# Placeholder GpSimd instruction in the closing blocks of the routed-expert gather and scatter loop

A Trainium2 kernel in raw Bass, reviewed for correctness before it was run.

## The reference

~~~python
import numpy as np
import jax
import jax.numpy as jnp
def _softmax(x, axis=-1):
    return jax.nn.softmax(x, axis=axis)
def _gelu(x):
    return jax.nn.gelu(x, approximate=True)
def _silu(x):
    return jax.nn.silu(x)
def _sigmoid(x):
    return jax.nn.sigmoid(x)
def _layernorm(x, axis=-1, eps=1e-05):
    m = jnp.mean(x, axis=axis, keepdims=True)
    v = jnp.var(x, axis=axis, keepdims=True)
    return (x - m) / jnp.sqrt(v + eps)
def _scatter_add(tgt, idx, src, axis=0):
    return tgt.at[idx].add(src)
def _segment_sum(src, seg, n):
    return jax.ops.segment_sum(src, seg, n)
kernel_name = 'mk_perceiver_d1_seqx_r2_e1df64'
def setup_inputs(seed: int=0):
    np.random.seed(seed)
    _w = jnp.asarray
    def _rec_inputs():
        import jax
        import jax.numpy as jnp
        _rk = jax.random.key(seed)
        x = 7.22e-05 + 1 * jax.random.normal(jax.random.fold_in(_rk, 1), (32, 64, 512), jnp.float32)
        _lenS = 64 - jax.random.randint(jax.random.fold_in(_rk, 7), (32,), 0, max(1, 64 // 4) + 1, jnp.int32)
        _lenS2 = 512 - jax.random.randint(jax.random.fold_in(_rk, 8), (32,), 0, max(1, 512 // 4) + 1, jnp.int32)
        _ctx_1024P = jax.random.normal(jax.random.fold_in(_rk, 11), (32, 16, 512), jnp.float32)
        _ctx_1024c = jax.random.dirichlet(jax.random.fold_in(_rk, 511), 0.3 * jnp.ones((16,), jnp.float32), (32, 512))
        _ctx_1024t = jnp.einsum('bsk,bkd->bsd', _ctx_1024c, _ctx_1024P)
        _ctx_1024t = _ctx_1024t * jax.lax.rsqrt(jnp.mean(jnp.square(_ctx_1024t)) + 1e-12) * 0.953939
        ctx_1024 = 4.13588e-05 + 0.999923 * (_ctx_1024t + 0.3 * jax.random.normal(jax.random.fold_in(_rk, 611), (32, 512, 512), jnp.float32))
        _validS = jnp.arange(64)[None, :] < _lenS[:, None]
        _validS2 = jnp.arange(512)[None, :] < _lenS2[:, None]
        _causal = jnp.tril(jnp.ones((64, 64), dtype=bool))
        mask_BxS2_ik1 = jnp.where(jnp.broadcast_to(_validS2[:, :], (32, 512)), 1, 0).astype(jnp.int32)
        return (x, ctx_1024, mask_BxS2_ik1)
    x, ctx_1024, mask_BxS2_ik1 = _rec_inputs()
    def _L0_xattn_setup():
        import jax, jax.numpy as jnp
        import numpy as np
        import math
        B, T, EMB = (4, 1024, 512)
        PAD_TAIL = 128
        key = jax.random.key(seed)
        kq, kk, kv = jax.random.split(key, 3)
        query = jax.random.normal(kq, (B, T, EMB), dtype=jnp.float32)
        k = jax.random.normal(kk, (B, T, EMB), dtype=jnp.float32)
        value = jax.random.normal(kv, (B, T, EMB), dtype=jnp.float32)
        attention_mask = jnp.concatenate([jnp.ones((B, T - PAD_TAIL), dtype=jnp.int32), jnp.zeros((B, PAD_TAIL), dtype=jnp.int32)], axis=1)
        return {'query': query, 'key': k, 'value': value, 'attention_mask': attention_mask}
    _L0_xattn_all = _L0_xattn_setup()
    _L0_xattn_in = {k: v for k, v in _L0_xattn_all.items() if k in ()}
    del _L0_xattn_all
    def _L0_attn_setup():
        import jax, jax.numpy as jnp
        import numpy as np
        key = jax.random.key(seed)
        ks = jax.random.split(key, 7)
        B, P, D = (4, 1024, 512)
        s = 1.0 / np.sqrt(D)
        return {'x': jax.random.normal(ks[0], (B, P, D), dtype=jnp.float32), 'Wq': jax.random.normal(ks[1], (D, D), dtype=jnp.float32) * s, 'bq': jnp.zeros((D,), dtype=jnp.float32), 'Wk': jax.random.normal(ks[2], (D, D), dtype=jnp.float32) * s, 'bk': jnp.zeros((D,), dtype=jnp.float32), 'Wv': jax.random.normal(ks[3], (D, D), dtype=jnp.float32) * s, 'bv': jnp.zeros((D,), dtype=jnp.float32)}
    _L0_attn_all = _L0_attn_setup()
    _L0_attn_in = {k: v for k, v in _L0_attn_all.items() if k in ('Wq', 'bq', 'Wk', 'bk', 'Wv', 'bv')}
    del _L0_attn_all
    def _L0_ffn_setup():
        import jax, jax.numpy as jnp
        import numpy as np
        B, S, H = (1, 1024, 512)
        E, K = (16, 4)
        G, TG = (4, 2)
        I_MOE = 256
        N_SH = 2
        SCALE = 2.5
        def _mlp(x, gw, uw, dw):
            return jax.nn.silu(x @ gw.T) * (x @ uw.T) @ dw.T
        def _route(x2d, router_weight, e_bias):
            T = x2d.shape[0]
            scores = jax.nn.sigmoid(x2d @ router_weight.T)
            sc = scores + e_bias[None, :]
            group_scores = jnp.sum(jax.lax.top_k(sc.reshape(T, G, E // G), 2)[0], axis=-1)
            _, gidx = jax.lax.top_k(group_scores, TG)
            gmask = jnp.zeros((T, G), sc.dtype).at[jnp.arange(T)[:, None], gidx].set(1.0)
            smask = jnp.repeat(gmask, E // G, axis=1)
            masked = jnp.where(smask > 0, sc, 0.0)
            _, tidx = jax.lax.top_k(masked, K)
            tw = jnp.take_along_axis(scores, tidx, axis=1)
            tw = tw / (jnp.sum(tw, axis=-1, keepdims=True) + 1e-20)
            tw = tw * SCALE
            return (tidx, tw)
        def _moe_forward(hidden_states, router_weight, e_bias, gate_w, up_w, down_w, sh_gate_w, sh_up_w, sh_down_w):
            orig_shape = hidden_states.shape
            x = hidden_states.reshape(-1, H)
            T = x.shape[0]
            tidx, tw = _route(x, router_weight, e_bias)
            g = jnp.einsum('th,eih->tei', x, gate_w)
            u = jnp.einsum('th,eih->tei', x, up_w)
            h = jax.nn.silu(g) * u
            yo = jnp.einsum('tei,ehi->teh', h, down_w)
            combine = jnp.zeros((T, E), tw.dtype).at[jnp.arange(T)[:, None], tidx].add(tw)
            routed = jnp.einsum('te,teh->th', combine, yo)
            shared = _mlp(hidden_states.reshape(-1, H), sh_gate_w, sh_up_w, sh_down_w)
            return (routed + shared).reshape(orig_shape)
        key = jax.random.key(seed)
        ks = jax.random.split(key, 9)
        s = 0.02
        return {'hidden_states': jax.random.normal(ks[0], (B, S, H), jnp.float32), 'router_weight': jax.random.normal(ks[1], (E, H), jnp.float32) * s, 'e_bias': jnp.zeros((E,), jnp.float32), 'gate_w': jax.random.normal(ks[2], (E, I_MOE, H), jnp.float32) * s, 'up_w': jax.random.normal(ks[3], (E, I_MOE, H), jnp.float32) * s, 'down_w': jax.random.normal(ks[4], (E, H, I_MOE), jnp.float32) * s, 'sh_gate_w': jax.random.normal(ks[5], (N_SH * I_MOE, H), jnp.float32) * s, 'sh_up_w': jax.random.normal(ks[6], (N_SH * I_MOE, H), jnp.float32) * s, 'sh_down_w': jax.random.normal(ks[7], (H, N_SH * I_MOE), jnp.float32) * s}
    _L0_ffn_all = _L0_ffn_setup()
    _L0_ffn_in = {k: v for k, v in _L0_ffn_all.items() if k in ('router_weight', 'e_bias', 'gate_w', 'up_w', 'down_w', 'sh_gate_w', 'sh_up_w', 'sh_down_w')}
    del _L0_ffn_all
    return {'x': x, 'ctx_1024': ctx_1024, 'mask_BxS2_ik1': mask_BxS2_ik1, 'L0_attn_Wq': _L0_attn_in['Wq'], 'L0_attn_bq': _L0_attn_in['bq'], 'L0_attn_Wk': _L0_attn_in['Wk'], 'L0_attn_bk': _L0_attn_in['bk'], 'L0_attn_Wv': _L0_attn_in['Wv'], 'L0_attn_bv': _L0_attn_in['bv'], 'L0_ffn_router_weight': _L0_ffn_in['router_weight'], 'L0_ffn_e_bias': _L0_ffn_in['e_bias'], 'L0_ffn_gate_w': _L0_ffn_in['gate_w'], 'L0_ffn_up_w': _L0_ffn_in['up_w'], 'L0_ffn_down_w': _L0_ffn_in['down_w'], 'L0_ffn_sh_gate_w': _L0_ffn_in['sh_gate_w'], 'L0_ffn_sh_up_w': _L0_ffn_in['sh_up_w'], 'L0_ffn_sh_down_w': _L0_ffn_in['sh_down_w']}
def reference(x, ctx_1024, mask_BxS2_ik1, L0_attn_Wq, L0_attn_bq, L0_attn_Wk, L0_attn_bk, L0_attn_Wv, L0_attn_bv, L0_ffn_router_weight, L0_ffn_e_bias, L0_ffn_gate_w, L0_ffn_up_w, L0_ffn_down_w, L0_ffn_sh_gate_w, L0_ffn_sh_up_w, L0_ffn_sh_down_w):
    import jax
    import jax.numpy as jnp
    def _L0_xattn_ref(query, key, value, attention_mask):
        import jax, jax.numpy as jnp
        import numpy as np
        import math
        B, T, EMB = (4, 1024, 512)
        PAD_TAIL = 128
        Bq, Tq, emb = query.shape
        Tk = key.shape[1]
        scale = 1.0 / math.sqrt(emb)
        scores = jnp.einsum('bqd,bkd->bqk', query, key) * scale
        neg_inf = jnp.float32(-jnp.inf)
        if Tq == Tk:
            causal = jnp.triu(jnp.ones((Tq, Tk), dtype=bool), k=1)
            scores = jnp.where(causal[None, :, :], neg_inf, scores)
        key_pad = (attention_mask == 0)[:, None, :]
        scores = jnp.where(key_pad, neg_inf, scores)
        attn = jax.nn.softmax(scores, axis=-1)
        out = jnp.einsum('bqk,bkd->bqd', attn, value)
        return out
    def _L0_attn_ref(x, Wq, bq, Wk, bk, Wv, bv):
        import jax, jax.numpy as jnp
        import numpy as np
        b, p, d = x.shape
        q = jnp.einsum('bpd,ed->bpe', x, Wq) + bq
        k = jnp.einsum('bpd,ed->bpe', x, Wk) + bk
        v = jnp.einsum('bpd,ed->bpe', x, Wv) + bv
        attn = jnp.einsum('bqd,bkd->bqk', q, k)
        causal = jnp.triu(jnp.ones((p, p), dtype=bool), k=1)
        attn = jnp.where(causal, -jnp.inf, attn)
        attn = attn / jnp.sqrt(jnp.asarray(d, dtype=attn.dtype))
        scores = jax.nn.softmax(attn, axis=-1)
        return jnp.einsum('bqk,bkd->bqd', scores, v)
    def _L0_ffn_ref(hidden_states, router_weight, e_bias, gate_w, up_w, down_w, sh_gate_w, sh_up_w, sh_down_w):
        import jax, jax.numpy as jnp
        import numpy as np
        B, S, H = (1, 1024, 512)
        E, K = (16, 4)
        G, TG = (4, 2)
        I_MOE = 256
        N_SH = 2
        SCALE = 2.5
        def _mlp(x, gw, uw, dw):
            return jax.nn.silu(x @ gw.T) * (x @ uw.T) @ dw.T
        def _route(x2d, router_weight, e_bias):
            T = x2d.shape[0]
            scores = jax.nn.sigmoid(x2d @ router_weight.T)
            sc = scores + e_bias[None, :]
            group_scores = jnp.sum(jax.lax.top_k(sc.reshape(T, G, E // G), 2)[0], axis=-1)
            _, gidx = jax.lax.top_k(group_scores, TG)
            gmask = jnp.zeros((T, G), sc.dtype).at[jnp.arange(T)[:, None], gidx].set(1.0)
            smask = jnp.repeat(gmask, E // G, axis=1)
            masked = jnp.where(smask > 0, sc, 0.0)
            _, tidx = jax.lax.top_k(masked, K)
            tw = jnp.take_along_axis(scores, tidx, axis=1)
            tw = tw / (jnp.sum(tw, axis=-1, keepdims=True) + 1e-20)
            tw = tw * SCALE
            return (tidx, tw)
        def _moe_forward(hidden_states, router_weight, e_bias, gate_w, up_w, down_w, sh_gate_w, sh_up_w, sh_down_w):
            orig_shape = hidden_states.shape
            x = hidden_states.reshape(-1, H)
            T = x.shape[0]
            tidx, tw = _route(x, router_weight, e_bias)
            g = jnp.einsum('th,eih->tei', x, gate_w)
            u = jnp.einsum('th,eih->tei', x, up_w)
            h = jax.nn.silu(g) * u
            yo = jnp.einsum('tei,ehi->teh', h, down_w)
            combine = jnp.zeros((T, E), tw.dtype).at[jnp.arange(T)[:, None], tidx].add(tw)
            routed = jnp.einsum('te,teh->th', combine, yo)
            shared = _mlp(hidden_states.reshape(-1, H), sh_gate_w, sh_up_w, sh_down_w)
            return (routed + shared).reshape(orig_shape)
        return _moe_forward(hidden_states, router_weight, e_bias, gate_w, up_w, down_w, sh_gate_w, sh_up_w, sh_down_w)
    x = x + _L0_xattn_ref(_layernorm(x, axis=-1), ctx_1024, ctx_1024, mask_BxS2_ik1)
    x = x + _L0_attn_ref(_layernorm(x, axis=-1), L0_attn_Wq, L0_attn_bq, L0_attn_Wk, L0_attn_bk, L0_attn_Wv, L0_attn_bv)
    x = x + _L0_ffn_ref(_layernorm(x, axis=-1), L0_ffn_router_weight, L0_ffn_e_bias, L0_ffn_gate_w, L0_ffn_up_w, L0_ffn_down_w, L0_ffn_sh_gate_w, L0_ffn_sh_up_w, L0_ffn_sh_down_w)
    return x
_drawn_inputs = setup_inputs
def setup_inputs(seed=0):
    import zlib
    import numpy as np
    out = dict(_drawn_inputs(seed))
    spreads = {'L0_attn_bq': (0.0, 0.484),
     'L0_attn_bk': (0.0, 0.8),
     'L0_attn_bv': (0.0, 0.1),
     'L0_ffn_e_bias': (0.0, 0.1)}
    factors = {}
    for name, (base, spread) in spreads.items():
        noise = np.random.default_rng([zlib.crc32(name.encode()), seed]).standard_normal(out[name].shape)
        drawn = base * np.exp(spread * noise) if base else spread * noise
        out[name] = jnp.asarray(drawn.astype(out[name].dtype))
    for name, factor in factors.items():
        out[name] = (out[name] * factor).astype(out[name].dtype)
    return out
~~~

## The kernel before

This version passed the check below.

Parts that the change does not touch are left out, as marked.

~~~python
import numpy as np
import concourse.bass as bass
from concourse import mybir
from contextlib import ExitStack
ALU = mybir.AluOpType
ACT = mybir.ActivationFunctionType
AX = mybir.AxisListType
F32 = mybir.dt.float32
F32R = mybir.dt.float32r
I32 = mybir.dt.int32
P = 128
NEG = -1e30
EPS = 1e-5
def perceiver_block(nc, x, ctx, ctxT, mask, WT, bqkv, rwT, ebias, ew, shw, out):
    B, TQ, D = x.shape
    TK = mask.shape[1]
    NT = B * TQ // P
    DC = D // P
    KC = TK // P
    SCALE = float(D) ** -0.5
    xf = x.rearrange("b q d -> (b q) d").rearrange("(t p) d -> p t d", p=P)
    E = rwT.shape[1]
    G, TG, K = 4, 2, 4
    EG = E // G
    WSCALE = 2.5
    I = ew.shape[2] // (3 * DC) // (D // DC // P) // P * P if False else 256
    IC = I // P
    GU = DC * 2 * I
    WE = GU + IC * D
    NROW = NT * P
    NB = (NROW * K + E * (P - 1)) // P
    NB += NB % 2
    NSH = shw.shape[0]
    XG = 4
    CH = 3
    SLOTS = 4
    WC = WE // CH
    outf = out[0:NROW, :].rearrange("(t p) d -> t p d", p=P)
    with ExitStack() as es:
        def sb(name, shape, dt=F32, st=es):
            return st.enter_context(nc.sbuf_tensor(name, shape, dt))
        def psum(name, shape=(P, 512)):
            return es.enter_context(nc.psum_tensor(name, list(shape), F32))
        def sem(name):
            return es.enter_context(nc.semaphore(name))
        xn3_dram = nc.dram_tensor("xn3_dram", [NROW + P, D], F32, kind="Internal").ap()
        list_dram = nc.dram_tensor("list_dram", [P * NB, 2], I32, kind="Internal").ap()
        xT3_dram = nc.dram_tensor("xT3_dram", [NT, P, D], F32, kind="Internal").ap()
        acc = sb("acc", [P, NT, D])
        rank_all = sb("rank_all", [P, NT, E])
        tw_all = sb("tw_all", [P, NT, E])
        sel_all = sb("sel_all", [P, NT, E])
        ebias_sb = sb("ebias_sb", [P, E])
        lower = sb("lower", [P, E, E])
        tri = sb("tri", [P, P])
        ones = sb("ones", [P, P])
        zero_row = sb("zero_row", [P, D])
        list_init = sb("list_init", [P, NB, 2], I32)
        en = sb("en", [P, E])
        den = sb("den", [P, E])
        sig = sb("sig", [P, E])
        sc = sb("sc", [P, E])
        pairs = sb("pairs", [P, G, 6])
        gs = sb("gs", [P, G])
        ggt = sb("ggt", [P, G, G])
        geq = sb("geq", [P, G, G])
        grank = sb("grank", [P, G])
        gmask = sb("gmask", [P, G])
        masked = sb("masked", [P, E])
        egt = sb("egt", [P, E, E])
        eeq = sb("eeq", [P, E, E])
        tw_raw = sb("tw_raw", [P, E])
        tw_sum = sb("tw_sum", [P, 1])
        tw_den = sb("tw_den", [P, 1])
        tw_inv = sb("tw_inv", [P, 1])
        ident = sb("ident", [P, P])
        rw_sb = sb("rw_sb", [P, DC, 16])
        raw = sb("raw", [P, 2, WE])
        w_raw = raw[:].rearrange("p s (a) -> p (s a)").rearrange("p (n c d) -> p n c d", n=3, c=DC)
        p1 = ExitStack()
        bias_sb = sb("bias_sb", [P, 3, D], st=p1)
        qkv = sb("qkv", [P, 3, D], st=p1)
        xn3 = sb("xn3", [P, D], st=p1)
        xT3 = sb("xT3", [P, DC, P], st=p1)
        qT = sb("qT", [P, DC, P], st=p1)
        kT = sb("kT", [P, DC, P], st=p1)
        sq_junk = sb("sq_junk", [P, D], st=p1)
        xn2 = sb("xn2", [P, D], st=p1)
        w_lo = sb("w_lo", [P, 3, DC, D], F32R, st=p1)
        ctxT_sb = sb("ctxT_sb", [P, 2, DC, TK], st=p1)
        ctx_sb = sb("ctx_sb", [P, 2, KC, D], st=p1)
        w_hi = sb("w_hi", [P, 3, DC, D], F32R, st=p1)
        s1 = sb("s1", [P, TK], st=p1)
        prob1 = sb("prob1", [P, TK], st=p1)
        prob1T = sb("prob1T", [P, KC, P], st=p1)
        mask_sb = sb("mask_sb", [P, TK], I32, st=p1)
        mask_bias = sb("mask_bias", [P, TK], st=p1)
        xT1 = sb("xT1", [P, DC, P], st=p1)
        xn1 = sb("xn1", [P, D], st=p1)
        xT2h = sb("xT2h", [P, DC, P], F32R, st=p1)
        xT2l = sb("xT2l", [P, DC, P], F32R, st=p1)
        causal = sb("causal", [P, P], st=p1)
        s2 = sb("s2", [P, P], st=p1)
        prob2 = sb("prob2", [P, P], st=p1)
        prob2T = sb("prob2T", [P, P], st=p1)
        rowsum = [sb(f"rowsum{n}", [P, 1], st=p1) for n in range(3)]
        nmean = [sb(f"nmean{n}", [P, 1], st=p1) for n in range(3)]
        veps = [sb(f"veps{n}", [P, 1], st=p1) for n in range(3)]
        rstd = [sb(f"rstd{n}", [P, 1], st=p1) for n in range(3)]
        sumsq = [sb(f"sumsq{n}", [P, 1], st=p1) for n in range(3)]
        minus_half = sb("minus_half", [P, 1], st=p1)
        nmax1 = sb("nmax1", [P, 1], st=p1)
        rsum1 = sb("rsum1", [P, 1], st=p1)
        rinv1 = sb("rinv1", [P, 1], st=p1)
        nmax2 = sb("nmax2", [P, 1], st=p1)
        rsum2 = sb("rsum2", [P, 1], st=p1)
        rinv2 = sb("rinv2", [P, 1], st=p1)
        psA = psum("psA")
        psS = psum("psS")
        psO = psum("psO")
        psQ = psum("psQ")
        psR = psum("psR")
        psB = psum("psB")
        psS2 = psum("psS2")
        psO2 = psum("psO2")
        p1.close()
        p2 = es
        wts = sb("wts", [P, SLOTS, 2, WE], F32R)
        sh_hi, sh_lo = [[wts[:, SLOTS - NSH + n, part] for n in range(NSH)] for part in range(2)]
        xh, xl = [None] * 2, [None] * 2
        xg = [None] * XG
        xh[1], xl[1] = sb("xh1", [P, DC, P], F32R), sb("xl1", [P, DC, P], F32R)
        xg[0], xg[1] = sb("xg0", [P, D]), sb("xg1", [P, D])
        xraw = sb("xraw", [P, 2, D])
        xh[0], xl[0] = sb("xh0", [P, DC, P], F32R), sb("xl0", [P, DC, P], F32R)
        sgate = sb("sgate", [P, I])
        hbuf = sb("hbuf", [P, I])
        hh = sb("hh", [P, IC, P], F32R)
        hl = sb("hl", [P, IC, P], F32R)
        xg[2], xg[3] = sb("xg2", [P, D]), sb("xg3", [P, D])
        run = [sb(f"run{q}", [P, NT, E]) for q in range(2)]
        pos = sb("pos", [P, NT, E])
        nb_cmp = sb("nb_cmp", [P, E, E])
        iota_m = sb("iota_m", [P, E])
        nblk = sb("nblk", [P, E])
        first_blk = sb("first_blk", [P, E])
        end_blk = sb("end_blk", [P, E])
        iota_b = sb("iota_b", [P, NB])
        be_cmp = sb("be_cmp", [P, NB, E])
        be = sb("be", [P, NB + 1])
        spl = sb("spl", [P, 3, NB])
        be_i = sb("be_i", [P, NB], I32)
        more_f = sb("more_f", [P, 1])
        more_i = sb("more_i", [P, 1], I32)
        more_groups = sb("more_groups", [P, 1], I32)
        split_f = sb("split_f", [P, NB])
        split_at = sb("split_at", [P, NB], I32)
        two = sb("two", [P, NB // 2 - 1])
        split_three = sb("split_three", [P, NB // 2 - 1], I32)
        five = [sb(f"five{q}", [P, NB // XG - 1]) for q in range(2)]
        experts_of = sb("experts_of", [P, NB // XG - 1], I32)
        pick = sb("pick", [P, NT, E])
        slot_f = sb("slot_f", [P, K, NT])
        slot_i = sb("slot_i", [P, NT, K], I32)
        slot_b = sb("slot_b", [P, NT, K], I32)
        slot_p = sb("slot_p", [P, NT, K], I32)
        addr = sb("addr", [P, NT, K], I32)
        entry = sb("entry", [P, NT, K, 2], I32)
        addr_st = [sb(f"addr_st{q}", [P, K], I32) for q in range(2)]
        entry_st = [sb(f"entry_st{q}", [P, K, 2], I32) for q in range(2)]
        yb = [sb(f"yb{q}", [P, D]) for q in range(2)]
        idxg = [sb(f"idxg{q}", [P, 1], I32) for q in range(XG)]
        idxs = [sb(f"idxs{q}", [P, 1], I32) for q in range(2)]
        idx_spare = sb("idx_spare", [P, 1], I32)
        list_sb = sb("list_sb", [P, NB, 2], I32)
        psX, psH = psA, psB
        psGU = [psQ, psR]
        psY = [psO, psO2]
        RT_GROUPS, RT_RANKS, RT = 14, 20, 24
        SPLIT_TILES = 4
        F_ADDR = 39
        F_TABLE = F_ADDR + 19
        SURE = NROW * K // P // XG - 1
        rw_loaded = sem("rw_loaded")
        x_loaded = sem("x_loaded")
        mask_loaded = sem("mask_loaded")
        ctxT_loaded = sem("ctxT_loaded")
        ctx_loaded = sem("ctx_loaded")
        wv_loaded = sem("wv_loaded")
        wq_loaded = sem("wq_loaded")
        wk_loaded = sem("wk_loaded")
        bias_loaded = sem("bias_loaded")
        xn3_stored = sem("xn3_stored")
        xT3_stored = sem("xT3_stored")
        out_stored = sem("out_stored")
        consts = sem("consts")
        ident_ready = sem("ident_ready")
        w_hi_ready = sem("w_hi_ready")
        w_lo_ready = sem("w_lo_ready")
        maskb_ready = sem("maskb_ready")
        s1_ready = sem("s1_ready")
        nmax1_ready = sem("nmax1_ready")
        v_ready = sem("v_ready")
        q_ready = sem("q_ready")
        k_ready = sem("k_ready")
        x1_ready = sem("x1_ready")
        xn1_ready = sem("xn1_ready")
        xn2_ready = sem("xn2_ready")
        s2_ready = sem("s2_ready")
        nmax2_ready = sem("nmax2_ready")
        x2_ready = sem("x2_ready")
        xn3_ready = sem("xn3_ready")
        xT2l_ready = sem("xT2l_ready")
        en_ready = sem("en_ready")
        route_step = sem("route_step")
        f_step = sem("f_step")
        rinv1_ready = sem("rinv1_ready")
        rinv2_ready = sem("rinv2_ready")
        sum1 = sem("sum1")
        mean1 = sem("mean1")
        mean2 = sem("mean2")
        mean3 = sem("mean3")
        sq1 = sem("sq1")
        sq2 = sem("sq2")
        sq3 = sem("sq3")
        veps1 = sem("veps1")
        veps2 = sem("veps2")
        veps3 = sem("veps3")
        rstd1 = sem("rstd1")
        rstd2 = sem("rstd2")
        rstd3 = sem("rstd3")
        p1_ready = sem("p1_ready")
        p1T_ready = sem("p1T_ready")
        qT_ready = sem("qT_ready")
        kT_ready = sem("kT_ready")
        p2_ready = sem("p2_ready")
        xT1_ready = sem("xT1_ready")
        p2T_ready = sem("p2T_ready")
        xT2h_ready = sem("xT2h_ready")
        xT3_ready = sem("xT3_ready")
        S1_done = sem("S1_done")
        v_done = sem("v_done")
        q_done = sem("q_done")
        k_done = sem("k_done")
        p1T_done = sem("p1T_done")
        qT_done = sem("qT_done")
        kT_done = sem("kT_done")
        O1_done = sem("O1_done")
        S2_done = sem("S2_done")
        xT1_done = sem("xT1_done")
        p2T_done = sem("p2T_done")
        O2_done = sem("O2_done")
        xT2_done = sem("xT2_done")
        xT3_done = sem("xT3_done")
        logits_done = sem("logits_done")
        ebias_loaded = sem("ebias_loaded")
        dummy_stored = sem("dummy_stored")
        list_inited = sem("list_inited")
        raw_loaded = sem("raw_loaded")
        xraw_loaded0 = sem("xraw_loaded0")
        xraw_loaded1 = sem("xraw_loaded1")
        sh_hi_ready = sem("sh_hi_ready")
        sh_lo_ready = sem("sh_lo_ready")
        e_hi_ready = sem("e_hi_ready")
        e_lo_ready = sem("e_lo_ready")
        c2 = sem("c2")
        prefix_done = sem("prefix_done")
        st_copied = sem("st_copied")
        scat0 = sem("scat0")
        scat1 = sem("scat1")
        list_loaded = sem("list_loaded")
        xh_ready = sem("xh_ready")
        xl_ready = sem("xl_ready")
        GU_done = sem("GU_done")
        silu_ready = sem("silu_ready")
        h_ready = sem("h_ready")
        HT_done = sem("HT_done")
        hh_ready = sem("hh_ready")
        hl_ready = sem("hl_ready")
        Y_done = sem("Y_done")
        acc_ready = sem("acc_ready")
        rxh_ready = sem("rxh_ready")
        rxl_ready = sem("rxl_ready")
        rGU_done = sem("rGU_done")
        rsilu_ready = sem("rsilu_ready")
        rh_ready = sem("rh_ready")
        rHT_done = sem("rHT_done")
        rhh_ready = sem("rhh_ready")
        rhl_ready = sem("rhl_ready")
        rY_done = sem("rY_done")
        y_ready = sem("y_ready")
        idxg_ready = sem("idxg_ready")
        idxs_ready = sem("idxs_ready")
        xg_loaded = [sem(f"xg_loaded{q}") for q in range(XG)]
        rXT_done = sem("rXT_done")
        spare_ready = sem("spare_ready")
        scattered0 = sem("scattered0")
        scattered1 = sem("scattered1")
        block = es.enter_context(nc.Block())
        def last_group(engine):
            return engine.value_load(more_groups[0:1, 0:1], min_val=0, max_val=NB // XG - 1 - SURE) + SURE
        @block.sync
        def _(sp):
            def load_mask(j):
                for h in range(2):
                    src = mask[bass.ds(2 * j + h, 1), :].to_broadcast([TQ, TK])
                    sp.dma_start(mask_sb[h * TQ:(h + 1) * TQ, :], src).then_inc(mask_loaded, 16)
            def load_ctxT(j):
                sp.dma_start(ctxT_sb[:].rearrange("p h c k -> p (h c k)"), ctxT[bass.ds(j, 1)].rearrange("o p k -> (o p) k")).then_inc(ctxT_loaded, 16)
            def load_ctx(j):
                sp.dma_start(ctx_sb[:].rearrange("p h c k -> p (h c k)"), ctx[bass.ds(j, 1)].rearrange("o p k -> (o p) k")).then_inc(ctx_loaded, 16)
            def load_x_tile(j):
                sp.dma_start(acc[:, bass.ds(j, 1), :].rearrange("p o d -> p (o d)"), xf[:, bass.ds(j, 1), :].rearrange("p o d -> p (o d)")).then_inc(x_loaded, 16)
            load_x_tile(0)
            load_mask(0)
            load_ctxT(0)
            load_ctx(0)
            sp.wait_ge(x_loaded, 16)
            load_x_tile(1)
# ... lines 320 to 333 left out
            sp.wait_ge(c2, 8)
            sp.dma_start(xn3_dram[NROW:NROW + P, :], zero_row[:]).then_inc(dummy_stored, 16)
            sp.dma_start(out[NROW:NROW + P, :], zero_row[:]).then_inc(dummy_stored, 16)
            sp.dma_start(list_dram.rearrange("(p b) w -> p b w", p=P), list_init[:]).then_inc(list_inited, 16)
            def sp_iter(i, C, nxt, nxt2, nxt3, first=False):
# ... lines 339 to 357 left out
            with sp.Fori(2, NT - 3) as i:
                sp_iter(i, True, True, True, True)
            sp_iter(NT - 3, True, True, True, False)
            sp_iter(NT - 2, True, True, False, False)
            sp.wait_ge(w_lo_ready, 3)
            for n in range(NSH):
                if n:
                    sp.wait_ge(raw_loaded, 16 * n)
                sp.dma_start(raw[:, n], shw[n]).then_inc(raw_loaded, 16)
            def load_x(t, q):
                sp.dma_start(xraw[:, q], xT3_dram[bass.ds(t, 1)].rearrange("o p d -> p (o d)")).then_inc((xraw_loaded0, xraw_loaded1)[q], 16)
            def load_expert(e):
                sp.wait_ge(sh_lo_ready, e + 1)
                sp.wait_ge(raw_loaded, 16 * (NSH + e))
                sp.dma_start(raw[:, e], ew[e]).then_inc(raw_loaded, 16)
            sp_iter(NT - 1, True, False, False, False)
            sp.wait_ge(O1_done, NT)
            sp.wait_ge(xT3_stored, 16 * (NT - 2))
            load_x(0, 0)
            load_x(1, 1)
            for i in (NT, NT + 1):
                sp_iter(i, True, False, False, False)
            sp.wait_ge(xT3_stored, 16 * NT)
            load_expert(0)
            load_expert(1)
            def sp_shared(t, q, more):
                if more:
                    sp.wait_ge(xl_ready, t + 1)
                    load_x(t + 2, q)
                sp.wait_ge(acc_ready, t + 1)
                sp.dma_start(outf[bass.ds(t, 1)].rearrange("o p d -> p (o d)"), acc[:, bass.ds(t, 1), :].rearrange("p o d -> p (o d)")).then_inc(out_stored, 16)
            with sp.Fori(0, NT // 2 - 1) as k:
                for q in range(2):
                    sp_shared(2 * k + q, q, True)
            for q in range(2):
                sp.wait_ge((scat0, scat1)[q], 16 * K * (NT // 2))
            sp.dma_start(list_sb[:], list_dram.rearrange("(p b) w -> p b w", p=P)).then_inc(list_loaded, 16)
            def load_next_expert(e):
                sp.wait_ge(raw_loaded, 16 * (e + NSH))
                sp.wait_ge(e_lo_ready, CH * (e - 1))
                sp.dma_start(raw[:, e % 2], ew[e]).then_inc(raw_loaded, 16)
            for t in (NT - 2, NT - 1):
                load_next_expert(t - NT + 4)
                sp_shared(t, t % 2, False)
            for e in range(4, E):
                load_next_expert(e)
            sp.wait_ge(out_stored, 16 * NT)
            sp.wait_ge(xn3_stored, 16 * NT)
            sp.wait_ge(dummy_stored, 32)
        @block.gpsimd
        def _(pool):
            pool.memset(minus_half[:], -0.5).then_inc(consts, 1)
            pool.memset(causal[:], 0.0).then_inc(consts, 1)
            pool.memset(ident[:], 0.0).then_inc(consts, 1)
            pool.wait_ge(consts, 3)
            pool.affine_select(out=ident[:], in_=ident[:], compare_op=ALU.not_equal, fill=1.0, base=0,
                               pattern=[[-1, P]], channel_multiplier=1).then_inc(ident_ready, 1)
            pool.affine_select(out=causal[:], in_=causal[:], compare_op=ALU.is_ge, fill=NEG, base=0,
                               pattern=[[-1, P]], channel_multiplier=1).then_inc(consts, 1)
            pool.wait_ge(consts, 4)
            pool.affine_select(out=causal[:, 0:TQ], in_=causal[:, 0:TQ], compare_op=ALU.is_ge, fill=NEG, base=TQ - 1,
                               pattern=[[0, TQ]], channel_multiplier=-1).then_inc(consts, 1)
            def rstd_step(n, j):
                ve, rs = ((veps1, rstd1), (veps2, rstd2), (veps3, rstd3))[n]
                pool.wait_ge(ve, j + 1)
                pool.tensor_tensor(rstd[n][:], veps[n][:], minus_half[:], ALU.pow).then_inc(rs, 1)
            def pool_iter(i, A, B):
                if A is not None and not (A == 'last'):
                    rstd_step(0, i + 1)
                if A is not None:
                    rstd_step(1, i)
                if B:
                    rstd_step(2, i - 1)
            rstd_step(0, 0)
            pool.memset(lower[:], 0.0).then_inc(c2, 1)
            pool.memset(tri[:], 1.0).then_inc(c2, 1)
            pool.memset(ones[:], 1.0).then_inc(c2, 1)
            pool.memset(list_init[:], 0).then_inc(c2, 1)
            pool.memset(zero_row[:], 0.0).then_inc(c2, 1)
            pool.wait_ge(c2, 5)
            pool.affine_select(out=lower[:], in_=lower[:], compare_op=ALU.is_ge, fill=1.0, base=0,
                               pattern=[[-1, E], [1, E]], channel_multiplier=0).then_inc(c2, 1)
            pool.affine_select(out=tri[:], in_=tri[:], compare_op=ALU.is_gt, fill=0.0, base=0,
                               pattern=[[1, P]], channel_multiplier=-1).then_inc(c2, 1)
            pool.iota(list_init[:, :, 0], pattern=[[0, NB]], base=NROW, channel_multiplier=1).then_inc(c2, 1)
            pool_iter(0, 'A', False)
            with pool.Fori(1, NT - 1) as i:
                pool_iter(i, 'A', True)
            pool_iter(NT - 1, 'last', True)
            pool_iter(NT, None, True)
            pool.wait_ge(xn3_stored, 16 * NT)
            pool.wait_ge(xT3_stored, 16 * NT)
            pool.wait_ge(logits_done, NT)
            pool.iota(iota_m[:], pattern=[[P, E]], base=0, channel_multiplier=0, allow_small_or_imprecise_dtypes=True).then_inc(c2, 1)
            pool.iota(iota_b[:], pattern=[[1, NB]], base=0, channel_multiplier=0, allow_small_or_imprecise_dtypes=True).then_inc(c2, 1)
            pool.iota(entry[:, :, :, 0], pattern=[[P, NT], [0, K]], base=0, channel_multiplier=1).then_inc(c2, 1)
            pool.wait_ge(list_inited, 16)
            pool.wait_ge(f_step, F_ADDR)
            def list_copy(t, q, wait):
                if wait:
                    pool.wait_ge((scat0, scat1)[q], 16 * K * (t // 2) if type(t) is int else 8 * K * (t - q))
                pool.tensor_copy(addr_st[q][:], addr[:, bass.ds(t, 1), :].rearrange("p o k -> p (o k)")).then_inc(st_copied, 1)
                pool.tensor_copy(entry_st[q][:].rearrange("p k w -> p (k w)").bitcast(F32), entry[:, bass.ds(t, 1)].rearrange("p o k w -> p (o k w)").bitcast(F32)).then_inc(st_copied, 1)
            def list_scatter(t, q):
                for r in range(K):
                    pool.indirect_dma_start(out=list_dram, out_offset=bass.IndirectOffsetOnAxis(ap=addr_st[q][:, r:r + 1], axis=0),
                                            in_=entry_st[q][:, r, :], in_offset=None).then_inc((scat0, scat1)[q], 16)
            list_copy(0, 0, False)
            pool.wait_ge(st_copied, 2)
            list_copy(1, 1, False)
            list_scatter(0, 0)
            with pool.Fori(1, NT // 2) as k:
                for q in range(2):
                    t = 2 * k - 1 + q
                    pool.wait_ge(st_copied, 2 * t + 2)
                    list_copy(t + 1, q, True)
                    list_scatter(t, 1 - q)
            pool.wait_ge(st_copied, 2 * NT)
            list_scatter(NT - 1, 1)
            def sc_sem(q):
                return (scattered0, scattered1)[q]
            def index(dst, b, done):
                pool.tensor_copy(dst[:], list_sb[:, bass.ds(b, 1), 0]).then_inc(done, 1)
            def gather(g):
                pool.indirect_dma_start(out=xg[g][:], out_offset=None, in_=xn3_dram,
                                        in_offset=bass.IndirectOffsetOnAxis(ap=idxg[g][:, 0:1], axis=0)).then_inc(xg_loaded[g], 16)
            def scatter(q):
                pool.indirect_dma_start(out=out, out_offset=bass.IndirectOffsetOnAxis(ap=idxs[q][:, 0:1], axis=0),
                                        in_=yb[q][:], in_offset=None, compute_op=ALU.add).then_inc(sc_sem(q), 16)
            def pool_block(b, m, first=False, more=True, next_index=True):
                q, g, after = m % 2, m % XG, (m + 1) % XG
                if more:
                    pool.wait_ge(idxg_ready, b + XG + 1)
                    pool.wait_ge(rXT_done, b + 1)
                index(idxs[q], b, idxs_ready)
                if more:
                    gather(g)
                if not first:
                    pool.wait_ge(sc_sem(1 - q), 16 * ((b + 1) // 2) if type(b) is int else 8 * (b + q))
                pool.wait_ge(idxs_ready, b + 1)
                pool.wait_ge(y_ready, b + 1)
                if next_index:
                    pool.wait_ge(xg_loaded[after], 16 * ((b + 1) // XG + 1) if type(b) is int else (16 // XG) * (b + 1 - after) + 16)
                    index(idxg[after], b + XG + 1, idxg_ready)
                elif not first:
                    index(idx_spare, b - XG, spare_ready)
                scatter(q)
            pool.wait_ge(list_loaded, 16)
            pool.wait_ge(xn3_stored, 16 * NT)
            pool.wait_ge(dummy_stored, 32)
            for g in range(XG):
                index(idxg[g], g, idxg_ready)
            pool.wait_ge(idxg_ready, XG)
            for g in range(XG):
                gather(g)
            pool.wait_ge(xg_loaded[0], 16)
            index(idxg[0], XG, idxg_ready)
            pool.wait_ge(out_stored, 16 * NT)
            pool_block(0, 0, first=True)
            def pool_group(k):
                for m in range(XG):
                    pool_block(XG * k + 1 + m, 1 + m)
            last = last_group(pool)
            with pool.Fori(0, SURE - 1) as k:
                pool_group(k)
            with pool.Fori(SURE - 1, NB // XG - 2) as k:
                with pool.If(last - k > 1):
                    pool_group(k)
            left = 2 * XG - 1
            for r in range(left):
                pool_block(XG * last + 1 + r - XG, 1 + r, more=r + XG < left, next_index=r + XG + 1 < left)
            for q in range(2):
                pool.wait_ge(sc_sem(q), (16 * XG // 2) * last + 16 * XG // 2)
        @block.scalar
        def _(act):
            def square_step(n, j):
                mean, sq = ((mean1, sq1), (mean2, sq2), (mean3, sq3))[n]
                act.wait_ge(mean, j + 1)
                act.activation(sq_junk[:], acc[:, bass.ds(j, 1), :].rearrange("p o d -> p (o d)"), ACT.Square, bias=nmean[n][:],
                               accum_out=sumsq[n][:]).then_inc(sq, 1)
            def act_iter(i, A, B, C, nxt):
                j = i - 1
                if C:
                    act.wait_ge(xT3_done, i - 1)
                    if not (type(i) is int and i == 2):
                        act.wait_ge(xT3_stored, 16 * (i - 2))
                    act.copy(xT3[:].rearrange("p c n -> p (c n)"), psA[:]).then_inc(xT3_ready, 1)
                if A:
                    act.wait_ge(nmax1_ready, i + 1)
                    act.activation(prob1[:], s1[:], ACT.Exp, bias=nmax1[:], accum_out=rsum1[:]).then_inc(p1_ready, 1)
                if nxt:
                    square_step(0, i + 1)
                if A:
                    act.wait_ge(p1T_done, i + 1)
                    act.copy(prob1T[:].rearrange("p c n -> p (c n)"), psA[:]).then_inc(p1T_ready, 1)
                if B:
                    act.wait_ge(qT_done, j + 1)
                    act.copy(qT[:].rearrange("p c n -> p (c n)"), psB[:]).then_inc(qT_ready, 1)
                if C:
                    act.wait_ge(logits_done, i - 1)
                    if not (type(i) is int and i == 2):
                        act.wait_ge(route_step, RT * (i - 3) + 1)
                    act.activation(en[:], psS2[:, P:P + E], ACT.Exp, scale=-1.0).then_inc(en_ready, 1)
                if B:
                    act.wait_ge(kT_done, j + 1)
                    act.copy(kT[:].rearrange("p c n -> p (c n)"), psA[:]).then_inc(kT_ready, 1)
                if nxt:
                    act.wait_ge(xT1_done, i + 2)
                    act.copy(xT1[:].rearrange("p c n -> p (c n)"), psB[:]).then_inc(xT1_ready, 1)
                if B:
                    act.wait_ge(nmax2_ready, j + 1)
                    act.activation(prob2[:], s2[:], ACT.Exp, bias=nmax2[:], accum_out=rsum2[:]).then_inc(p2_ready, 1)
                if type(i) is int and i == NT:
                    silu_unit(0, 0, GU_done, silu_ready, h_ready, True)
                if type(i) is int and i == 0:
                    w_hi_part(2, wv_loaded)
                if B:
                    act.wait_ge(p2T_done, j + 1)
                    act.copy(prob2T[:], psA[:, 0:P]).then_inc(p2T_ready, 1)
                if type(i) is int and i == NT:
                    h_hi(0, HT_done, hh_ready)
                if A:
                    square_step(1, i)
                if A:
                    act.wait_ge(xT2_done, i + 1)
                    act.copy(xT2h[:].rearrange("p c n -> p (c n)"), psB[:]).then_inc(xT2h_ready, 1)
                if type(i) is int and i == 0:
                    w_hi_part(0, wq_loaded)
                    w_hi_part(1, wk_loaded)
                if B:
                    square_step(2, j)
            def w_hi_part(n, loaded):
                act.wait_ge(loaded, 16)
                act.copy(w_hi[:, n].rearrange("p c n -> p (c n)"), w_raw[:, n].rearrange("p c n -> p (c n)")).then_inc(w_hi_ready, 1)
            def x_hi(t, q):
                act.wait_ge((xraw_loaded0, xraw_loaded1)[q], 16 * (t // 2 + 1) if type(t) is int else 8 * (t - q) + 16)
                act.copy(xh[q][:].rearrange("p c n -> p (c n)"), xraw[:, q]).then_inc(xh_ready, 1)
            def silu_unit(u, q, done, ready, h_ready, first):
                act.wait_ge(done, u + 1)
                if not first:
                    act.wait_ge(h_ready, u)
                act.activation(sgate[:], psGU[q][:, 0:I], ACT.Silu).then_inc(ready, 1)
            def h_hi(u, done, ready):
                act.wait_ge(done, u + 1)
                act.copy(hh[:].rearrange("p c n -> p (c n)"), psH[:, 0:I]).then_inc(ready, 1)
            def shared_hi(n):
                if n == 0:
                    act.wait_ge(O1_done, NT)
                else:
                    act.wait_ge(k_done, NT)
                act.wait_ge(raw_loaded, 16 * (n + 1))
                act.copy(sh_hi[n], raw[:, n]).then_inc(sh_hi_ready, 1)
            def e_split_hi(part):
                e, c = divmod(part, CH)
                if e < 2:
                    act.wait_ge(raw_loaded, 16 * (NSH + 1 + e))
                    act.copy(wts[:, e, 0, c * WC:(c + 1) * WC], raw[:, e, c * WC:(c + 1) * WC]).then_inc(e_hi_ready, 1)
            square_step(0, 0)
            act.wait_ge(xT1_done, 1)
            act.copy(xT1[:].rearrange("p c n -> p (c n)"), psB[:]).then_inc(xT1_ready, 1)
            act_iter(0, True, False, False, True)
            act_iter(1, True, True, False, True)
            act_iter(2, True, True, True, True)
            with act.Fori(3, NT - 1) as i:
                act_iter(i, True, True, True, True)
            act_iter(NT - 1, True, True, True, False)
            shared_hi(0)
            x_hi(0, 0)
            act_iter(NT, False, True, True, False)
            shared_hi(1)
            act_iter(NT + 1, False, False, True, False)
            def act_shared(t, q, more, units=range(NSH), part=None):
                for h in units:
                    u = NSH * t + h
                    silu_unit(u, h, GU_done, silu_ready, h_ready, False)
                    if h == 1 and more:
                        x_hi(t + 1, 1 - q)
                    h_hi(u, HT_done, hh_ready)
                    if part is not None:
                        e_split_hi(part + h)
            act_shared(0, 0, True, units=(1,))
            act_shared(1, 1, True)
            with act.Fori(1, NT // 2 - SPLIT_TILES // 2) as k:
                for q in range(2):
                    act_shared(2 * k + q, q, True)
            for t in range(NT - SPLIT_TILES, NT):
                act_shared(t, t % 2, t + 1 < NT, part=NSH * (t - NT + SPLIT_TILES))
            def rx_hi(b, q):
                act.wait_ge(rXT_done, b + 1)
                act.copy(xh[q][:].rearrange("p c n -> p (c n)"), psX[:]).then_inc(rxh_ready, 1)
            def split_part(nxt, part):
# ... lines 649 to 1032 left out
        def _(pe):
# ... lines 1034 to 1143 left out
            def gate_up(q, qx, hi, lo, done):
                W = lambda a: (lambda c: a(slice(c * 2 * I, (c + 1) * 2 * I)))
                three(psGU[q], ((xh[qx], W(hi)), (xh[qx], W(lo)), (xl[qx], W(hi))), DC, True, True).then_inc(done, 1)
            def down(q, hi, lo, first, last):
                W = lambda a: (lambda c: a(slice(GU + c * D, GU + (c + 1) * D)))
# ... lines 1149 to 1246 left out
def layout(x, ctx_1024, mask_BxS2_ik1, L0_attn_Wq, L0_attn_bq, L0_attn_Wk, L0_attn_bk, L0_attn_Wv, L0_attn_bv,
           L0_ffn_router_weight, L0_ffn_e_bias, L0_ffn_gate_w, L0_ffn_up_w, L0_ffn_down_w, L0_ffn_sh_gate_w, L0_ffn_sh_up_w, L0_ffn_sh_down_w):
    P = 128
    B, TK, D = ctx_1024.shape
# ... lines 1251 to 1258 left out
    E, I, _ = L0_ffn_gate_w.shape
# ... lines 1260 to 1268 left out
def kernel(**inputs):
# ... lines 1270 to 1277 left out
    for name, a in laid.items():
        a = _np.ascontiguousarray(a)
        arrays[f"in_{name}_dram"] = a
        args[name] = nc.dram_tensor(f"in_{name}_dram", a.shape, _mybir.dt.from_np(a.dtype), kind="ExternalInput").ap()
    rows = shape[0] * shape[1]
    args["out"] = nc.dram_tensor("out_0_dram", (rows + P, shape[2]), _mybir.dt.float32, kind="ExternalOutput").ap()
# ... lines 1284 to 1287 left out
~~~

## The change

The last routed blocks have no further gather index to prepare, so the GpSimd stream runs a placeholder instruction there before each scatter, in the place where the other blocks copy an index. The change replaces that placeholder: it no longer copies a list entry at a run-time block number, but adds two fixed `[P, 1]` float operands into `idx_spare`. `idx_spare` becomes float32 to match, and `spare_ready` is still incremented once per placeholder. No result of the kernel depends on the value written.

~~~diff
--- before.py
+++ after.py
@@ -170,9 +170,9 @@
         entry_st = [sb(f"entry_st{q}", [P, K, 2], I32) for q in range(2)]
         yb = [sb(f"yb{q}", [P, D]) for q in range(2)]
         idxg = [sb(f"idxg{q}", [P, 1], I32) for q in range(XG)]
         idxs = [sb(f"idxs{q}", [P, 1], I32) for q in range(2)]
-        idx_spare = sb("idx_spare", [P, 1], I32)
+        idx_spare = sb("idx_spare", [P, 1])
         list_sb = sb("list_sb", [P, NB, 2], I32)
         psX, psH = psA, psB
         psGU = [psQ, psR]
         psY = [psO, psO2]
@@ -499,9 +499,9 @@
                 if next_index:
                     pool.wait_ge(xg_loaded[after], 16 * ((b + 1) // XG + 1) if type(b) is int else (16 // XG) * (b + 1 - after) + 16)
                     index(idxg[after], b + XG + 1, idxg_ready)
                 elif not first:
-                    index(idx_spare, b - XG, spare_ready)
+                    pool.tensor_tensor(idx_spare[:], zero_row[:, 0:1], minus_half[:], ALU.add).then_inc(spare_ready, 1)
                 scatter(q)
             pool.wait_ge(list_loaded, 16)
             pool.wait_ge(xn3_stored, 16 * NT)
             pool.wait_ge(dummy_stored, 32)
~~~

## The check

The check is the build for the chip, then a run in the instruction-level simulator with its race detector on. The run must end, and the outputs must be finite and agree with the reference within bounds. The ways it can end:

A. it passes
B. a data race: two accesses to the same memory (SBUF, PSUM or DRAM) that nothing orders, a PSUM bank conflict among them
C. a semaphore race: a wait that different increments can meet, or an increment or clear that is not ordered with a wait and can change what the wait sees
D. deadlock or hang: instructions wait on each other for ever, whether the build finds the cycle, the simulator stops, or the run times out
E. NaN or inf turns up in an output or on the way
F. wrong values: finite, but they differ from the reference by more than the check allows
G. a read of memory that was never written or still holds another tile's data, or an access out of bounds
H. the build refuses the kernel: no space, an operand or instruction that the hardware rules do not allow, or a check of the builder such as low-precision accumulation
I. the chip stops the program with an error

## The review, before the run

**Where the new instruction runs.** `left = 2 * XG - 1` is 7, and `next_index=r + XG + 1 < left` holds only for r = 0 and 1. The `elif not first` arm therefore runs for r = 2..6, which is five times, after the dynamic loops. The old code incremented `spare_ready` at the same five places, so semaphore totals are unchanged. No wait was added or removed, so no new cycle can form.

**Lifetime of `minus_half` (least trust).** It is allocated with `st=p1`, and `p1.close()` runs before the phase-two tensors are allocated. Those tensors take the same bytes, so by the tail `minus_half` no longer holds -0.5.

Offsets from the start of p1, per partition:
- The tensors from `bias_sb` to `prob2T` take 126976 bytes. Fifteen `[P, 1]` tensors follow, then `minus_half`.
- In phase two, `wts` to `nb_cmp` also end at 126976. Then come `iota_m` (to 127040), `nblk`, `first_blk` and `end_blk` (to 127232), `iota_b` (to 127552) and `be_cmp` (to 132672).
- With 4-byte packing `minus_half` is at 127036, the last word of `iota_m`. With 32-byte slots it is at 127456, inside `iota_b`. With 64-byte slots it falls in `be_cmp`.

The visible guards support this stack layout. For example, `shared_hi(0)` waits for `O1_done`, and its slot covers `ctxT_sb` and part of `ctx_sb`.

**Is that read a race?** All candidate bytes are routing tables built before the expert blocks. `iota_m` and `iota_b` are written once, by GpSimd itself, with increments of `c2`. The vector engine builds the addresses and block table from them. GpSimd then waits `f_step` at `F_ADDR`, and in every block waits `y_ready`, which follows the completed table. The tail read comes after `pool.wait_ge(y_ready, b + 1)`. No visible later code writes these tables, and the large buffers that are rewritten late (`xg`, `yb`, `wts`, `hh`) lie elsewhere. Part of the vector code is not shown, so this rests on the tables being built once.

**Is it an unwritten or non-finite read?** The iota tables hold small finite floats, such as 1920 in the last column of `iota_m`; `be_cmp` should hold comparison results. The sum is finite.

**Would use after close be refused?** Every p1 tensor is already used after `p1.close()`, because all engine programs are written below it. The builder evidently accepts such handles. The close also precedes every instruction, so it leaves no runtime event for the simulator. A checker that tied bytes to the name of their last writer could object; that is the main remaining doubt.

**Does the wrong value matter?** `idx_spare` has no reader in the visible code. The scatter uses `idxs[q]` and `yb[q]`, and gathers use `idxg`. The sum could be anything finite.

**`zero_row`.** It comes from `es`, so its memory is not reused. It is written by `pool.memset(zero_row[:], 0.0)` and covered by `pool.wait_ge(c2, 5)`. The two DMAs that also use it only read it.

**`idx_spare` rewritten without a wait.** GpSimd writes it five times on the same partitions, as before. The Trainium skill's GPSIMD Engine Reference gives each core its own 16 partitions, and its warning concerns data written by a different core. This elementwise add does not cross partitions, and what orders the rewrites is the wait on `idxs_ready` at b + 1 in each block: GpSimd makes that increment after the previous block's placeholder, so the wait covers that write.

**Operands and space.** Both inputs and the output are float32 `[P, 1]` in SBUF, with no PSUM operand. `rstd_step` already runs a GpSimd `tensor_tensor` of this shape, with `minus_half` as an input. `idx_spare` stays 4 bytes per partition, so the nearly full SBUF layout does not move.

**Scatter order.** The waits on `sc_sem(1 - q)`, `idxs_ready` and `y_ready` before `scatter(q)` are unchanged. So are the final waits for both scatter semaphores.

The operand is stale and its value is not the one its name promises, but the read is ordered, finite and without effect.

Chances: A 84%, B 5%, C 1%, D 1%, E 1%, F 1%, G 5%, H 1%, I 1%.
Forecast: A.

## The result

The version read memory that it had not written, or went out of bounds.

~~~text
RuntimeError: Attempt to read data for sbuf tensor minus_half (id: 76) accessed memory that's potentially conflicting with
  - iota_b (line 41, 
~~~

## The repair

A later version passed the same check. Against the failing version:

~~~diff
--- before.py
+++ after.py
@@ -165,19 +165,19 @@
         slot_b = sb("slot_b", [P, NT, K], I32)
         slot_p = sb("slot_p", [P, NT, K], I32)
         addr = sb("addr", [P, NT, K], I32)
         entry = sb("entry", [P, NT, K, 2], I32)
         addr_st = [sb(f"addr_st{q}", [P, K], I32) for q in range(2)]
         entry_st = [sb(f"entry_st{q}", [P, K, 2], I32) for q in range(2)]
         yb = [sb(f"yb{q}", [P, D]) for q in range(2)]
         idxg = [sb(f"idxg{q}", [P, 1], I32) for q in range(XG)]
         idxs = [sb(f"idxs{q}", [P, 1], I32) for q in range(2)]
-        idx_spare = sb("idx_spare", [P, 1])
+        spare = sb("spare", [P, 1])
         list_sb = sb("list_sb", [P, NB, 2], I32)
         psX, psH = psA, psB
         psGU = [psQ, psR]
         psY = [psO, psO2]
         RT_GROUPS, RT_RANKS, RT = 14, 20, 24
         SPLIT_TILES = 4
         F_ADDR = 39
         F_TABLE = F_ADDR + 19
         SURE = NROW * K // P // XG - 1
@@ -494,19 +494,19 @@
                     gather(g)
                 if not first:
                     pool.wait_ge(sc_sem(1 - q), 16 * ((b + 1) // 2) if type(b) is int else 8 * (b + q))
                 pool.wait_ge(idxs_ready, b + 1)
                 pool.wait_ge(y_ready, b + 1)
                 if next_index:
                     pool.wait_ge(xg_loaded[after], 16 * ((b + 1) // XG + 1) if type(b) is int else (16 // XG) * (b + 1 - after) + 16)
                     index(idxg[after], b + XG + 1, idxg_ready)
                 elif not first:
-                    pool.tensor_tensor(idx_spare[:], zero_row[:, 0:1], minus_half[:], ALU.add).then_inc(spare_ready, 1)
+                    pool.tensor_tensor(spare[:], zero_row[:, 0:1], zero_row[:, 1:2], ALU.add).then_inc(spare_ready, 1)
                 scatter(q)
             pool.wait_ge(list_loaded, 16)
             pool.wait_ge(xn3_stored, 16 * NT)
             pool.wait_ge(dummy_stored, 32)
             for g in range(XG):
                 index(idxg[g], g, idxg_ready)
             pool.wait_ge(idxg_ready, XG)
             for g in range(XG):
                 gather(g)
~~~

## Why

**The fault.** The new placeholder reads `minus_half[:]` in the closing blocks:

`pool.tensor_tensor(idx_spare[:], zero_row[:, 0:1], minus_half[:], ALU.add).then_inc(spare_ready, 1)`

`minus_half` is a phase-one tensor: `minus_half = sb("minus_half", [P, 1], st=p1)`. Its stack is closed by `p1.close()`, and the phase-two tensors are then allocated over the same bytes.

**Why `iota_b` is the other party.** Sizes are per partition, counted from the start of the `p1` stack.
- The `p1` tensors from `bias_sb` to `prob2T` take 126976 bytes. Fifteen `[P, 1]` tensors follow, and `minus_half` is the sixteenth.
- In phase two, `wts` to `nb_cmp` also end at 126976. `iota_m`, `nblk`, `first_blk` and `end_blk` take 64 bytes each, to 127232.
- NB is 10224 // 128 = 79, made even: 80. So `iota_b` covers 127232 to 127552.
- If each `[P, 1]` tensor takes 32 bytes, `minus_half` is at 126976 + 15 × 32 = 127456, inside `iota_b`, at its element 56.

The 32-byte step is inferred. Steps of 4, 8, 16 or 64 bytes would land in `iota_m`, `nblk`, `end_blk` or `be_cmp`, so it is the power of two that agrees with the message.

**The order on GpSimd.**
1. `pool.memset(minus_half[:], -0.5)` writes the word.
2. Every `rstd_step` reads it. The last is in `pool_iter(NT, None, True)`.
3. `pool.iota(iota_b[:], ...)` overwrites the bytes.
4. The closing blocks read them again under the name `minus_half`. `r + XG + 1 < left` is 7 < 7 at r = 2, so the `elif not first` arm is first taken there in code order.

Up to step 2 the bytes hold what was written as `minus_half`. At step 4 they hold `iota_b`, and the tool objects to "read data for sbuf tensor minus_half". The complaint is about whose data the bytes hold. The printed text reports neither a missing wait nor a wrong value.

**The repair.** The line that removes the fault is the changed `tensor_tensor`. Its inputs become `zero_row[:, 0:1]` and `zero_row[:, 1:2]`. `zero_row` is allocated on `es`, so phase two never takes its bytes. `pool.memset(zero_row[:], 0.0)` writes it, covered by `pool.wait_ge(c2, 5)`. This is a cure: the late read of released memory is gone, and both operands hold what their name says.

The rename of `idx_spare` to `spare` has no part in it. Shape, dtype and place in the allocation order are unchanged. Since the version without the name `idx_spare` passed, no other line that ran used that tensor.

Keeping `minus_half` and allocating it on `es` ahead of the `p1` tensors should also remove the conflict, if four more bytes per partition (or their padded slot) fit (not run).

**Not settled.** The message is cut after `iota_b (line 41,`, so other conflicting tensors may have been listed. It does not name the trip. Whether this read would have met any other objection is not shown.

## On a chip

Probably only the checker objects. By the computed layout the chip would read 56.0 from `iota_b` in place of -0.5 and write a finite number to a tensor that nothing else uses. This rests on the code, the inferred 32-byte slots and the passing repair that drops the name `idx_spare`; no chip run is shown.

## The review in hindsight

The review found the cause and even listed `iota_b` at offset 127456 as a candidate, but forecast A and gave G 5%.

The step that went wrong is what the review drew from these sentences: "Every p1 tensor is already used after `p1.close()`, because all engine programs are written below it. The builder evidently accepts such handles. The close also precedes every instruction, so it leaves no runtime event for the simulator." It treated the Python `close()` as the event that matters. The event is the write of the overlapping tensor.

The passing version showed only that `minus_half` may be read before that write. GpSimd's own order shows the difference: all `rstd_step` calls end at `pool_iter(NT, None, True)`, `pool.iota(iota_b[:], ...)` comes after, and the new read comes later still. No earlier visible read of `minus_half` crosses that line, so the old pass said nothing about it.

The section "Is it an unwritten or non-finite read?" took the bytes as written and asked whether they were finite. It did not weigh that they no longer held `minus_half`'s data, which the review had itself found under "Lifetime of `minus_half`". The review named the right doubt, "A checker that tied bytes to the name of their last writer could object", and left it as a remark. Ordered, finite and without effect were taken as enough.

## What to carry to other kernels

When a change adds a late read of a tensor from a scope that has been closed, find the first write to any tensor laid over its bytes and see which comes first, by program order on one engine or by the waits between engines. Earlier reads of the same tensor that passed prove nothing about the late one if they all come before that write. A read whose result nobody uses is still checked, so give placeholder instructions operands that live for the whole kernel.
